# A change to a kernel

A Trainium2 kernel in raw Bass. Each change is traced through the code before it is run; then its result is given, and at the end why.

## The inputs

From the reference program:

~~~python
kernel_name = 'mk_adaln_d2_jaxref_r8_f47d68'
~~~

The reference program's inputs, by name, type and shape:

~~~text
L0_attn_x: float32 [8, 512, 128]
L0_attn_w_in: float32 [256, 128]
L0_attn_b_in: float32 [256]
L0_attn_w_out: float32 [128, 128]
L0_attn_b_out: float32 [128]
L0_attn_m_in_w: float32 [512, 128]
L0_attn_conv_w: float32 [256, 1, 4]
L0_attn_conv_b: float32 [256]
L0_attn_xproj_w: float32 [40, 256]
L0_attn_dt_w: float32 [256, 8]
L0_attn_dt_b: float32 [256]
L0_attn_A_log: float32 [256, 16]
L0_attn_Dp: float32 [256]
L0_attn_m_out_w: float32 [128, 256]
L0_ffn_wg: float32 [128, 8]
L0_ffn_W1: float32 [8, 128, 512]
L0_ffn_b1: float32 [8, 512]
L0_ffn_W2: float32 [8, 512, 128]
L0_ffn_b2: float32 [8, 128]
L0_c: float32 [8, 128]
L0_wmod: float32 [128, 768]
L1_attn_W_qkv: float32 [384, 128]
L1_attn_W_o: float32 [128, 128]
L1_ffn_router_weight: float32 [16, 128]
L1_ffn_e_bias: float32 [16]
L1_ffn_gate_w: float32 [16, 64, 128]
L1_ffn_up_w: float32 [16, 64, 128]
L1_ffn_down_w: float32 [16, 128, 64]
L1_ffn_sh_gate_w: float32 [128, 128]
L1_ffn_sh_up_w: float32 [128, 128]
L1_ffn_sh_down_w: float32 [128, 128]
L1_c: float32 [8, 128]
L1_wmod: float32 [128, 768]
~~~

## The kernel

This version passes the check below. Parts that the changes do not touch are left out, as marked.

~~~python
from contextlib import ExitStack
import concourse.bass as bass
from concourse import mybir
F32 = mybir.dt.float32
BF16 = mybir.dt.bfloat16
U32 = mybir.dt.uint32
ALU = mybir.AluOpType
ACT = mybir.ActivationFunctionType
AX = mybir.AxisListType
ds = bass.ds
P = 128
B = 8
T = 512
N = B * T
NT = N // P
# ... lines 16 to 20 left out
UNITS = 2 * B
XW = T + PAD
EPS = 1e-5
PACK1 = dict(ident=P, center=P, mean=P, eps=1, pick=32, c0=B, c1=B, wmod0=6 * P, wmod1=6 * P,
# ... lines 25 to 32 left out
OFF1, WIDTH1 = offsets(PACK1)
# ... lines 34 to 48 left out
RC = E1 * I1 // P
FC = RC + 1
ROUTED_SCALE = 2.5
PACK4 = dict(router=E1, e_bias=E1, ramp16=E1, before=GROUPS * GROUPS, spread=RC * P, gate_w=FC * P, up_w=FC * P, down_w=FC * P)
OFF4, WIDTH4 = offsets(PACK4)
def setup_stage(nc, x, slots, pack1, W, xT, mod, convW, negA, sel, identb):
    w = lambda name: W[:, OFF1[name][0]:OFF1[name][1]]
    with ExitStack() as ctx:
        sb = lambda name, shape, dt=F32: ctx.enter_context(nc.sbuf_tensor(name, shape, dt))
        sem = lambda name: ctx.enter_context(nc.semaphore(name))
        xtok = sb("xtok", [P, NT, P])
        zeros = sb("zeros", [P, SLOT_TILES * P])
        silu_c = sb("silu_c", [P, 2 * B])
        gsign = sb("gsign", [P, 2, 2, B])
        gabs = sb("gabs", [P, 2, 2, B])
        xps = [ctx.enter_context(nc.psum_tensor(f"xps{i}", [P, 4 * P], F32)) for i in range(2)]
        mps = ctx.enter_context(nc.psum_tensor("mps", [P, 2 * 6 * B], F32))
        w_loaded, x_loaded = sem("w_loaded"), sem("x_loaded")
        xps_ready, xT_ready, silu_ready = sem("xps_ready"), sem("xT_ready"), sem("silu_ready")
        mps_ready, mod_step, conv_step, prepared = sem("mps_ready"), sem("mod_step"), sem("conv_step"), sem("prepared")
        zeroed = sem("zeroed")
        with nc.Block() as block:
            @block.sync
            def _(sp):
                sp.dma_start(W[:, :], pack1).then_inc(w_loaded, 16)
                sp.dma_start(xtok[:, :, :], x.rearrange("(n p) d -> p n d", p=P)).then_inc(x_loaded, 16)
            @block.tensor
            def _(pe):
                pe.wait_ge(w_loaded, 16)
                pe.wait_ge(x_loaded, 16)
                for i in range(NT // 4):
                    if i >= 2:
                        pe.wait_ge(xT_ready, i - 1)
                    for k in range(4):
                        last = nc.tensor.transpose(xps[i % 2][:, k * P:(k + 1) * P], xtok[:, 4 * i + k, :], w("ident"))
                    last.then_inc(xps_ready, 1)
                pe.wait_ge(silu_ready, 1)
                for layer in range(2):
                    wm = w(f"wmod{layer}")
                    for j in range(6):
                        col = (layer * 6 + j) * B
                        last = nc.tensor.matmul(mps[:, col:col + B], wm[:, j * P:(j + 1) * P],
                                                silu_c[:, layer * B:(layer + 1) * B], start=True, stop=True)
                last.then_inc(mps_ready, 1)
            @block.scalar
            def _(act):
                act.wait_ge(w_loaded, 16)
                nc.scalar.activation(silu_c[:, :], W[:, OFF1["c0"][0]:OFF1["c1"][1]], ACT.Silu).then_inc(silu_ready, 1)
                nc.scalar.activation(negA[:, :], w("a_log"), ACT.Exp).then_inc(prepared, 1)
                act.wait_ge(prepared, 1)
                nc.scalar.mul(negA[:, :], negA[:, :], -1.0).then_inc(prepared, 1)
                nc.scalar.copy(identb[:, :], w("ident")).then_inc(prepared, 1)
            @block.vector
            def _(dve):
                for i in range(NT // 4):
                    dve.wait_ge(xps_ready, i + 1)
                    nc.vector.tensor_copy(xT[:, i * 4 * P:(i + 1) * 4 * P], xps[i % 2][:, :]).then_inc(xT_ready, 1)
                dve.wait_ge(mps_ready, 1)
                nc.vector.tensor_copy(mod[:, :, :, :], mps[:, :].rearrange("p (l j b) -> p l j b", l=2, j=6)).then_inc(mod_step, 1)
                dve.wait_ge(mod_step, 1)
                scales = mod[:, :, :, :].rearrange("p l (h j) b -> p l h j b", h=2)
                for layer in range(2):
                    nc.vector.tensor_scalar(scales[:, layer, :, 1, :], scales[:, layer, :, 1, :], 1.0, None, ALU.add).then_inc(mod_step, 1)
                    gate = scales[:, layer, :, 2, :]
                    nc.vector.tensor_scalar(gsign[:, layer], gate, 0.0, 2.0, ALU.is_ge, ALU.mult).then_inc(mod_step, 1)
                    nc.vector.scalar_tensor_tensor(gabs[:, layer], gate, -1.0, gate, ALU.mult, ALU.max).then_inc(mod_step, 1)
                    dve.wait_ge(mod_step, 5 * layer + 4)
                    nc.vector.tensor_scalar(gabs[:, layer], gabs[:, layer], 0.25, None, ALU.max).then_inc(mod_step, 1)
                    dve.wait_ge(mod_step, 5 * layer + 5)
                    nc.vector.scalar_tensor_tensor(gate, gsign[:, layer], -1.0, gabs[:, layer], ALU.add, ALU.mult).then_inc(mod_step, 1)
            @block.gpsimd
            def _(pool):
                nc.gpsimd.memset(zeros[:, :], 0.0).then_inc(conv_step, 1)
                pool.wait_ge(conv_step, 1)
                pool.dma_start(slots[0:SLOT_TILES * P, :].rearrange("(p n) d -> p (n d)", p=P), zeros[:, :]).then_inc(zeroed, 16)
                pool.wait_ge(w_loaded, 16)
                for k in range(KC):
                    nc.gpsimd.tensor_tensor(convW[:, k, :], W[:, OFF1["m_in"][0]:OFF1["m_in"][0] + NCH * P],
                                            w("conv_w")[:, k * NCH * P:(k + 1) * NCH * P], ALU.mult).then_inc(conv_step, 1)
                nc.gpsimd.tensor_copy(sel[:, :, :], w("pick")[0:96, :].unsqueeze(2).to_broadcast([96, 32, P])).then_inc(conv_step, 1)
# ... lines 129 to 180 stand in the diff
        ps = [ctx.enter_context(nc.psum_tensor(f"xp_ps{i}", [P, T], F32)) for i in range(4)]
        sem = lambda name: ctx.enter_context(nc.semaphore(name))
        xp_ps_ready, xp_done, pad_done = sem("xp_ps_ready"), sem("xp_done"), sem("pad_done")
        with nc.Block() as block:
            @block.tensor
            def _(pe):
                with pe.Fori(0, B // 2) as i:
                    for k in range(4):
                        pe.wait_ge(xp_done, 4 * i + k + 1)
                        nc.tensor.matmul(ps[k][:, :], w("w_in")[:, (k % 2) * P:(k % 2 + 1) * P],
                                         hT[:, ds((2 * i + k // 2) * T, T)], start=True, stop=True).then_inc(xp_ps_ready, 1)
            @block.scalar
            def _(act):
                act.sem_inc(xp_done, 4)
                with act.Fori(0, B // 2) as i:
                    for k in range(4):
                        act.wait_ge(xp_ps_ready, 4 * i + k + 1)
                        src = ps[k][:, :] if k % 2 == 0 else ps[k][:, ::-1]
                        nc.scalar.activation(XP[:, ds((4 * i + k + 1) * XW + PAD, T)], src, ACT.Identity,
                                             bias=w("b_in")[:, k % 2:k % 2 + 1]).then_inc(xp_done, 1)
            @block.gpsimd
            def _(pool):
                nc.gpsimd.memset(XP[:, :].rearrange("p (u t) -> p u t", t=XW)[:, :, 0:PAD], 0.0).then_inc(pad_done, 1)
def mamba_stage(nc, W, XP, convW, negA, sel):
    w = lambda name: W[:, OFF1[name][0]:OFF1[name][1]]
    with ExitStack() as ctx:
        sb = lambda name, shape, dt=F32: ctx.enter_context(nc.sbuf_tensor(name, shape, dt))
        ps = lambda name: ctx.enter_context(nc.psum_tensor(name, [P, T], F32))
        sem = lambda name: ctx.enter_context(nc.semaphore(name))
        pre = sb("pre", [P, 4 * T])
        UZ = [sb(f"UZ{i}", [P, 4 * T]) for i in range(2)]
        xd = sb("xd", [P, T])
        ST = [sb(f"ST{i}", [96, T], BF16) for i in range(2)]
        r1 = sb("r1", [96, T])
        m1 = sb("m1", [96, T], BF16)
        xdt = sb("xdt", [P, NCH * T])
        ab = sb("ab", [P, NCH * T])
        DT = [sb(f"DT{i}", [P, NCH * T]) for i in range(2)]
        DU = [sb(f"DU{i}", [P, NCH * T]) for i in range(2)]
        CS = [sb(f"CS{i}", [P, T]) for i in range(4)]
        DA = [sb(f"DA{i}", [P, NCH * T]) for i in range(4)]
        DB = [sb(f"DB{i}", [P, NCH * T]) for i in range(2)]
        H = [sb(f"H{i}", [P, T]) for i in range(8)]
        PR = [sb(f"PR{i}", [P, T]) for i in range(8)]
        YZ = sb("YZ", [P, NCH * T])
        psB = [ps("psB0"), ps("psB1")]
        psC = [ps("psC0"), ps("psC1")]
        psY = [ps("psY0"), ps("psY1")]
        banks = [ps("pp0"), ps("pp1")]
        B_ready, C_ready, Y_done, pp_ready = sem("B_ready"), sem("C_ready"), sem("Y_done"), sem("pp_ready")
        pp_copied, silu_done, softplus_step, cs_ready, dA_ready = (
            sem("pp_copied"), sem("silu_done"), sem("softplus_step"), sem("cs_ready"), sem("dA_ready"))
        mult_done, scan_done, dt_ready, du_ready, fin_step, fin_done = (
            sem("mult_done"), sem("scan_done"), sem("dt_ready"), sem("du_ready"), sem("fin_step"), sem("fin_done"))
        prod_ready, rest_ready, split_step = sem("prod_ready"), sem("rest_ready"), sem("split_step")
        chunk = lambda t, c: t[:, c * T:(c + 1) * T]
        ORDER = (1, 2, 0, 3, 4, 5, 6, 7)
        place = lambda u, k: 0 if isinstance(u, int) and u == UNITS - 1 else ORDER.index(k)
        used = lambda u, k: 8 * u + 7 + place(u, k)
        bank = lambda u, k: banks[(k - 1 if u is None else 7 + place(u, k)) % 2]
        STEPS = {3: (1, 2), 5: (0,), 6: (3,), 7: (4,), 10: (5,), 11: (6,), 12: (7,)}
        def pe_step(pe, k, u, v, pv):
            pp = bank(u, k)
            if u is not None or k > 2:
                pe.wait_ge(pp_copied, (used(u, k) if u is not None else k - 1) - 1)
            if k == 0:
                pe.wait_ge(fin_done, u + 1)
                for c in range(NCH):
                    last = nc.tensor.matmul(pp[:, :], w("m_out")[:, c * P:(c + 1) * P], chunk(YZ, c), start=c == 0, stop=c == NCH - 1)
            elif k in (1, 2):
                for tap in range(KC):
                    last = nc.tensor.matmul(pp[:, :], convW[:, tap, (k - 1) * P:k * P], XP[:, ds((v + 1) * XW + tap, T)],
                                            start=tap == 0, stop=tap == KC - 1)
            elif k in (3, 4):
                last = nc.tensor.matmul(pp[:, :], w("m_in")[:, (k - 1) * P:k * P], XP[:, ds((v + 1) * XW + PAD, T)], start=True, stop=True)
            elif k == 5:
                pe.wait_ge(silu_done, v + 1)
                for c in range(NCH):
                    last = nc.tensor.matmul(pp[0:104, :], w("xproj")[:, c * 104:(c + 1) * 104], chunk(UZ[pv], c), start=c == 0, stop=c == NCH - 1)
            else:
# ... lines 261 to 271 left out
        def pe_turn(pe, u, p, more):
            for j in range(3, NS + 3):
# ... lines 274 to 282 left out
                for c in range(NCH):
# ... lines 284 to 287 left out
                    nc.tensor.matmul(psY[c][:, :], w("ident"), PR[n % 8][:, :],
                                     start=j == 3, stop=j == NS + 2).then_inc(Y_done, 1)
        def act_step(act, k, u, v, pv):
            pp = bank(u, k)
            act.wait_ge(pp_ready, used(u, k) + 1 if u is not None else k)
            if k == 0:
                nc.scalar.copy(XP[:, ds(u * XW + PAD, T)], pp[:, ::-1] if pv else pp[:, :]).then_inc(pp_copied, 1)
            elif k <= 4:
                if u is not None:
                    act.wait_ge(silu_done, v)
                if k <= 2:
                    nc.scalar.activation(chunk(pre, k - 1), pp[:, :], ACT.Identity, bias=w("conv_b")[:, k - 1:k]).then_inc(pp_copied, 1)
                else:
                    nc.scalar.activation(chunk(pre, k - 1), pp[:, :], ACT.Identity).then_inc(pp_copied, 1)
# ... lines 302 to 306 left out
            else:
                if u is not None:
                    act.wait_ge(dt_ready, v)
                nc.scalar.activation(chunk(xdt, k - 6), pp[:, :], ACT.Identity, bias=w("dt_b")[:, k - 6:k - 5]).then_inc(pp_copied, 1)
# ... lines 311 to 315 left out
            if k == 7:
# ... lines 317 to 319 left out
                nc.scalar.activation(ab[:, :], ab[:, :], ACT.Exp, scale=-1.0).then_inc(softplus_step, 1)
                act.wait_ge(softplus_step, 3 * v + 2)
                nc.scalar.activation(ab[:, :], ab[:, :], ACT.Ln, bias=1.0).then_inc(softplus_step, 1)
# ... lines 323 to 340 left out
        def act_da(act, g, s, p, first):
            for c in range(NCH):
                if not first:
                    act.wait_ge(scan_done, 2 * g + c - 7)
                nc.scalar.activation(chunk(DA[s % 4], c), chunk(DT[p], c), ACT.Exp, scale=negA[:, c * NS + s:c * NS + s + 1]).then_inc(dA_ready, 1)
        def dve_state(dve, g, s, p, first):
# ... lines 347 to 349 left out
            nc.vector.tensor_tensor(DB[s % 2][:, :].rearrange("p (c t) -> p c t", c=NCH),
                                    DU[p][:, :].rearrange("p (c t) -> p c t", c=NCH),
                                    psB[s % 2][:, :].unsqueeze(1).to_broadcast([P, NCH, T]), ALU.mult).then_inc(mult_done, 1)
            for c in range(NCH):
# ... lines 354 to 357 left out
                nc.vector.tensor_tensor_scan(H[(2 * s + c) % 8][:, :], chunk(DA[s % 4], c), chunk(DB[s % 2], c), 0.0,
                                             ALU.mult, ALU.add).then_inc(scan_done, 1)
        def dve_dt(dve, v, pv):
# ... lines 361 to 363 left out
            nc.vector.tensor_tensor(DU[pv][:, :], DT[pv][:, :], UZ[pv][:, 0:NCH * T], ALU.mult).then_inc(du_ready, 1)
        def dve_turn(dve, u, p, more):
# ... lines 366 to 378 left out
            for c in range(NCH):
                nc.vector.scalar_tensor_tensor(chunk(YZ, c), chunk(UZ[p], c), w("d_skip")[:, c:c + 1], psY[c][:, :],
                                               ALU.mult, ALU.add).then_inc(fin_step, 1)
            dve.wait_ge(fin_step, 2 * u + 4)
            nc.vector.tensor_tensor(YZ[:, :], YZ[:, :], UZ[p][:, NCH * T:], ALU.mult).then_inc(fin_done, 1)
        def pool_state(pool, g, s):
            for c in range(NCH):
# ... lines 386 to 390 left out
                nc.gpsimd.tensor_tensor(PR[(2 * s + c) % 8][:, :], H[(2 * s + c) % 8][:, :], CS[s % 4][:, :], ALU.mult).then_inc(prod_ready, 1)
        def pool_split_rest(pool, v, pv, copied):
            pool.wait_ge(pp_copied, copied)
# ... lines 394 to 408 left out
        with nc.Block() as block:
            @block.tensor
            def _(pe):
                pe.sem_inc(Y_done, 8)
# ... lines 413 to 417 left out
                with pe.Fori(0, B - 1) as i:
# ... lines 419 to 428 left out
            def _(act):
# ... lines 430 to 436 left out
                with act.Fori(0, B - 1) as i:
# ... lines 438 to 444 left out
            def _(dve):
                dve.sem_inc(fin_step, 2)
# ... lines 447 to 452 left out
                with dve.Fori(0, B - 1) as i:
# ... lines 454 to 458 left out
            def _(pool):
                pool.sem_inc(prod_ready, 8)
# ... lines 461 to 463 left out
                with pool.Fori(0, B - 1) as i:
# ... lines 465 to 468 left out
def mamba_outputs_stage(nc, W, XP, xT, gate):
    w = lambda name: W[:, OFF1[name][0]:OFF1[name][1]]
    with ExitStack() as ctx:
        ps = [ctx.enter_context(nc.psum_tensor(f"wo_ps{i}", [P, T], F32)) for i in range(2)]
        gated = [ctx.enter_context(nc.sbuf_tensor(f"wo_gated{i}", [P, T], F32)) for i in range(2)]
        sem = lambda name: ctx.enter_context(nc.semaphore(name))
        wo_ready, gated_ready, res_done = sem("wo_ready"), sem("gated_ready"), sem("res_done")
        with nc.Block() as block:
            @block.tensor
            def _(pe):
                with pe.Fori(0, B // 2) as i:
                    for u in range(2):
                        b = 2 * i + u
                        pe.wait_ge(gated_ready, b + 1)
                        nc.tensor.matmul(ps[u][:, :], w("w_out"), XP[:, ds((2 * b + 1) * XW + PAD, T)], start=True, stop=False)
                        nc.tensor.matmul(ps[u][:, :], w("w_out"), XP[:, ds((2 * b + 2) * XW + PAD, T)], start=False, stop=True).then_inc(wo_ready, 1)
            @block.vector
            def _(dve):
                dve.sem_inc(gated_ready, 2)
                with dve.Fori(0, B // 2) as i:
                    for u in range(2):
# ... lines 490 to 492 left out
                        nc.vector.tensor_scalar(gated[u][:, :], ps[u][:, :], w("b_out"), gate(b), ALU.add, ALU.mult).then_inc(gated_ready, 1)
            @block.gpsimd
            def _(pool):
                pool.sem_inc(res_done, 2)
                with pool.Fori(0, B // 2) as i:
                    for u in range(2):
                        b = 2 * i + u
                        pool.wait_ge(gated_ready, b + 3)
                        nc.gpsimd.tensor_tensor(xT[:, ds(b * T, T)], xT[:, ds(b * T, T)], gated[u][:, :], ALU.add).then_inc(res_done, 1)
def route_stage(nc, W, W2, pack2, hT, slots, cw, gather_at):
    w = lambda name: W2[:, OFF2[name][0]:OFF2[name][1]]
    with ExitStack() as ctx:
        sb = lambda name, shape, dt=F32: ctx.enter_context(nc.sbuf_tensor(name, shape, dt))
        sem = lambda name: ctx.enter_context(nc.semaphore(name))
# ... lines 507 to 513 left out
        psL = ctx.enter_context(nc.psum_tensor("psL", [P, NT, E0], F32))
        psP = ctx.enter_context(nc.psum_tensor("psP", [P, NT, E0], F32))
        psN = ctx.enter_context(nc.psum_tensor("psN", [P, NT, E0], F32))
        tps = [ctx.enter_context(nc.psum_tensor(f"tps{i}", [P, 4, P], F32)) for i in range(2)]
# ... lines 518 to 520 left out
        wide = lambda t: t[:, :].unsqueeze(2).to_broadcast([P, NT, E0])
        with nc.Block() as block:
# ... lines 523 to 526 left out
            def _(pe):
                pe.wait_ge(loaded, 16)
                for t in range(NT):
                    last = nc.tensor.matmul(psL[:, t, :], hT[:, t * P:(t + 1) * P], w("wg"), start=True, stop=True)
                last.then_inc(logits_ready, 1)
                for i in range(NT // 4):
                    if i >= 2:
                        pe.wait_ge(htok_ready, i - 1)
                    for k in range(4):
                        t = 4 * i + k
                        last = nc.tensor.transpose(tps[i % 2][:, k, :], hT[:, t * P:(t + 1) * P], W[:, 0:P])
# ... lines 538 to 550 left out
            def _(dve):
# ... lines 552 to 562 left out
                then(v.reciprocal(sm[:, :], sm[:, :]))
                then(v.tensor_tensor(sc[:, :, :], ex[:, :, :], wide(sm), ALU.mult))
                then(v.tensor_reduce(top[:, :], sc[:, :, :], AX.X, ALU.max))
                then(v.tensor_tensor(key[:, :, :], sc[:, :, :], wide(top), ALU.is_ge))
                then(v.tensor_tensor(key[:, :, :], key[:, :, :], w("ramp").unsqueeze(1).to_broadcast([P, NT, E0]), ALU.mult))
# ... lines 568 to 571 left out
                then(v.tensor_tensor_scan(incl[:, :, :].rearrange("p e t -> p (e t)"), w("not_first"),
                                          tot[:, :, :].rearrange("p e t -> p (e t)"), 0.0, ALU.mult, ALU.add))
                then(v.tensor_tensor(incl[:, :, :], incl[:, :, :], tot[:, :, :], ALU.subtract))
                then(v.tensor_tensor(pos[:, :, :], psP[:, :, :], incl[:, :, :].rearrange("p e t -> p t e"), ALU.add))
                then(v.tensor_tensor(pos[:, :, :], pos[:, :, :], oh[:, :, :], ALU.mult))
                then(v.tensor_reduce(rank[:, :], pos[:, :, :], AX.X, ALU.add))
                then(v.tensor_scalar(ok[:, :], rank[:, :], float(CAP), None, ALU.is_le))
                then(v.tensor_tensor(cw[:, :], top[:, :], ok[:, :], ALU.mult))
                then(v.tensor_scalar(slot[:, :], m8[:, :], float(-CAP), float(E0 * CAP - 1), ALU.mult, ALU.add))
                then(v.tensor_tensor(slot[:, :], slot[:, :], rank[:, :], ALU.add))
                then(v.tensor_tensor(send[:, :], slot[:, :], w("overflow"), ALU.subtract))
                then(v.tensor_tensor(send[:, :], send[:, :], ok[:, :], ALU.mult))
# ... lines 584 to 595 left out
def experts_stage(nc, W, W2, slots, results, w1, b1, w2):
# ... lines 597 to 599 left out
    with ExitStack() as ctx:
        sb = lambda name, shape, dt=F32: ctx.enter_context(nc.sbuf_tensor(name, shape, dt))
        sem = lambda name: ctx.enter_context(nc.semaphore(name))
# ... lines 603 to 609 left out
        tps = [ctx.enter_context(nc.psum_tensor(f"stp{i}", [P, 4, P], F32)) for i in range(2)]
        psH = [ctx.enter_context(nc.psum_tensor(f"psH{i}", [P, HALF], F32)) for i in range(4)]
        psO = [ctx.enter_context(nc.psum_tensor(f"psO{i}", [P, P], F32)) for i in range(2)]
# ... lines 613 to 620 left out
        with nc.Block() as block:
            @block.sync
            def _(sp):
                for i in range(4):
                    sp.dma_start(stok[:, cuts[i]:cuts[i + 1], :], src[:, cuts[i]:cuts[i + 1], :]).then_inc(s_loaded[i], 16)
                with sp.Fori(0, E0 // 2) as i:
                    for q in range(2):
                        e = 2 * i + q
                        sp.wait_ge(O_ready, RT * e + RT)
                        sp.dma_start(W1R[q][:, :], w1[ds(e * P, P), :]).then_inc(w_loaded[q], 16)
                        sp.dma_start(B1R[q][:, :], b1[ds(e * P, P), :]).then_inc(w_loaded[q], 16)
                        sp.dma_start(W2R[q][:, :, :], w2[ds(e * F0, F0), :].rearrange("(c p) d -> p c d", p=P)).then_inc(w_loaded[q], 16)
            @block.tensor
            def _(pe):
                pe.sem_inc(O_ready, 2 * RT)
                pe.sem_inc(H_ready, 8)
                for g, tiles in enumerate(groups):
# ... lines 638 to 641 left out
                    for k, t in enumerate(tiles):
                        if t in cuts:
                            pe.wait_ge(s_loaded[cuts.index(t)], 16)
                        last = nc.tensor.transpose(tps[g % 2][:, k, :], stok[:, t, :], W[:, 0:P])
                    last.then_inc(tps_ready, 1)
                pe.wait_ge(sT_ready, len(groups))
                with pe.Fori(0, E0 // 2) as i:
                    for q in range(2):
                        pe.wait_ge(w_loaded[q], 48 * i + 48)
                        for n, (at, wide) in enumerate(parts):
                            for f in range(NF):
                                k = 16 * i + 8 * q + 4 * n + f
                                pe.wait_ge(hs_ready, k + 1)
                                nc.tensor.matmul(psH[f][:, 0:wide], W1R[q][:, f * P:(f + 1) * P],
                                                 sT[:, ds((2 * i + q) * CAP + at, wide)], start=True, stop=True).then_inc(H_ready, 1)
# ... lines 657 to 666 left out
            def _(act):
                act.sem_inc(hs_ready, 4)
                with act.Fori(0, E0 // 2) as i:
                    for q in range(2):
                        act.wait_ge(O_ready, RT * (2 * i + q) + RT)
                        for n, (at, wide) in enumerate(parts):
                            for f in range(NF):
                                act.wait_ge(H_ready, 16 * i + 8 * q + 4 * n + f + 9)
                                nc.scalar.activation(hs[q][:, f, at:at + wide], psH[f][:, 0:wide], ACT.Gelu,
                                                     bias=B1R[q][:, f:f + 1]).then_inc(hs_ready, 1)
            @block.vector
            def _(dve):
# ... lines 679 to 682 left out
                dve.sem_inc(yt_ready, 2)
                with dve.Fori(0, E0 // 2) as i:
                    for q in range(2):
                        for r in range(RT):
                            rows = min(ROWS, CAP - r * ROWS)
                            dve.wait_ge(O_ready, RT * (2 * i + q) + r + 1 + 2 * RT)
                            nc.vector.tensor_tensor(yt[0:rows, ds(((2 * i + q) * RT + r) * P, P)], psO[r % 2][0:rows, :],
                                                    w("b2")[0:rows, ds((2 * i + q) * P, P)], ALU.add).then_inc(yt_ready, 1)
            @block.gpsimd
            def _(pool):
                with pool.Fori(0, E0 // 2) as i:
                    for q in range(2):
                        pool.wait_ge(yt_ready, RT * (2 * i + q + 1) + 2)
                        full = (RT - 1) * ROWS
                        pool.dma_start(results[ds((2 * i + q) * CAP, full), :].rearrange("(r p) d -> p r d", p=ROWS),
                                       yt[0:ROWS, ds((2 * i + q) * RT * P, (RT - 1) * P)].rearrange("p (r d) -> p r d", d=P)).then_inc(stored, 16)
                        pool.dma_start(results[ds((2 * i + q) * CAP + full, CAP - full), :],
                                       yt[0:CAP - full, ds(((2 * i + q) * RT + RT - 1) * P, P)]).then_inc(stored, 16)
                pool.wait_ge(stored, 32 * E0)
def combine_stage(nc, W, results, cw, gather_at, xT, gate):
    with ExitStack() as ctx:
        sb = lambda name, shape, dt=F32: ctx.enter_context(nc.sbuf_tensor(name, shape, dt))
        sem = lambda name: ctx.enter_context(nc.semaphore(name))
        gtok, scaled = sb("gtok", [P, NT, P]), sb("scaled", [P, NT, P])
        ps = [ctx.enter_context(nc.psum_tensor(f"gps{i}", [P, 4 * P], F32)) for i in range(2)]
        gathered = [sem(f"gathered{i}") for i in range(NT // 4)]
        scaled_ready, ps_ready, res_done = sem("scaled_ready"), sem("gps_ready"), sem("g_res_done")
        with nc.Block() as block:
# ... lines 711 to 716 left out
            def _(act):
                for t in range(NT):
                    if t % 4 == 0:
                        act.wait_ge(gathered[t // 4], 64)
                    nc.scalar.activation(scaled[:, t, :], gtok[:, t, :], ACT.Copy, scale=cw[:, t:t + 1]).then_inc(scaled_ready, 1)
            @block.tensor
            def _(pe):
                for i in range(NT // 4):
# ... lines 725 to 727 left out
                    for k in range(4):
                        last = nc.tensor.transpose(ps[i % 2][:, k * P:(k + 1) * P], scaled[:, 4 * i + k, :], W[:, 0:P])
                    last.then_inc(ps_ready, 1)
            @block.vector
            def _(dve):
                for i in range(NT // 4):
                    dve.wait_ge(ps_ready, i + 1)
                    x = xT[:, i * T:(i + 1) * T]
                    nc.vector.scalar_tensor_tensor(x, ps[i % 2][:, :], gate(i), x, ALU.mult, ALU.add).then_inc(res_done, 1)
def attention_stage(nc, W, pack3, scratch, m_scratch, hT, xT, identb, gate):
    w = lambda name: W3[:, OFF3[name][0]:OFF3[name][1]]
    ident = W[:, 0:P]
# ... lines 740 to 744 left out
    with ExitStack() as ctx:
        sb = lambda name, shape, dt=F32: ctx.enter_context(nc.sbuf_tensor("a_" + name, shape, dt))
        ps = lambda name: ctx.enter_context(nc.psum_tensor("a_" + name, [P, T], F32))
        sem = lambda name: ctx.enter_context(nc.semaphore("a_" + name))
# ... lines 749 to 763 left out
        psM = [ps("psM0"), ps("psM1")]
        psS = [ps(f"psS{i}") for i in range(4)]
        psO, mb = ps("psO"), ps("mb")
# ... lines 767 to 794 left out
        def turns(eng, body):
            with eng.Fori(0, 3) as i:
# ... lines 797 to 802 left out
        def pe_use(pe, name, n, t2, p1):
            if n is not None:
                pe.wait_ge(mb_used, n)
            if name[0] in "qk":
                last = nc.tensor.matmul(mb[:, :], w("w" + name), hT[:, ds(t2 * T, T)], start=True, stop=True)
# ... lines 808 to 810 left out
            elif name[0] == "G":
                for j in range(QT):
                    last = nc.tensor.transpose(mb[:, j * P:(j + 1) * P], OT[int(name[1]) % 2][:, j * P:(j + 1) * P], ident)
# ... lines 814 to 817 left out
            elif name == "F":
                for j in range(QT):
                    last = nc.tensor.transpose(mb[:, j * P:(j + 1) * P], OTK[:, j, :], ident)
# ... lines 821 to 899 left out
        def act_exps(act, t, p, k):
            for u in range(5):
# ... lines 902 to 907 left out
                nc.scalar.activation(PT[k % 2][u][:, :], psS[(5 * k + u) % 4][:, :], ACT.Exp, scale=DK ** -0.5).then_inc(E_done, 1)
# ... lines 909 to 915 left out
        def act_turn(act, c):
            for slot in range(1, 9):
# ... lines 918 to 921 left out
                if slot == 2 and c.more_m:
                    act.wait_ge(mb_ready, 9 if isinstance(c.t, int) and c.t == 0 else v_used(c.t))
                    nc.scalar.copy(HB[:, :], hT[:, ds((c.t + 1) * T, T)]).then_inc(hb_ready, 1)
# ... lines 925 to 940 left out
        def dve_maxima(dve, n0, t1, half, a, b):
# ... lines 942 to 947 left out
            if b == NG:
# ... lines 949 to 952 left out
                v.tensor_scalar(NR[:, :, :], MX[:, :, hs], -1.0, None, ALU.mult).then_inc(m_step, 1)
# ... lines 954 to 961 left out
        def dve_use(dve, name, n, t, t2, p1):
            dve.wait_ge(mb_ready, n + 1)
            v = nc.vector
            if name[0] in "qk":
# ... lines 966 to 970 left out
                v.tensor_tensor((TB if swap else TA)[:, :], mb[:, :], w("sin" if swap else "cos"), ALU.mult).then_inc(mb_used, 1)
            elif name == "V":
                v.tensor_copy(VA[p1][:, :, :, 0:DK], mb[:, :].rearrange("p (i h r) -> p i h r", i=QT, r=DK)).then_inc(mb_used, 1)
            elif name[0] == "G":
                g = int(name[1])
                o = mb[:, :].rearrange("p (j c r) -> p j c r", j=QT, c=4)
                v.reciprocal(rec[:, :, :], o[:, :, :, DK]).then_inc(x_done, 1)
                dve.wait_ge(x_done, 5 * t + g + 1)
                v.tensor_tensor(OTK[:, :, 32 * g:32 * g + 32].rearrange("p j (c r) -> p j c r", c=4), o[:, :, :, 0:DK],
                                rec[:, :, :].unsqueeze(3).to_broadcast([P, QT, 4, DK]), ALU.mult).then_inc(mb_used, 1)
# ... lines 981 to 988 left out
            else:
                x = xT[:, ds(t * T, T)]
                v.scalar_tensor_tensor(x, mb[:, :], gate(t), x, ALU.mult, ALU.add).then_inc(mb_used, 1)
        def dve_turn(dve, c):
# ... lines 993 to 1003 left out
            for name in TAIL:
                use(name)
                if name == "G3":
                    dve.sem_inc(x_done, 1)
# ... lines 1008 to 1037 left out
        with nc.Block() as block:
# ... lines 1039 to 1079 left out
            def _(act):
# ... lines 1081 to 1083 left out
                nc.scalar.copy(HB[:, :], hT[:, 0:T]).then_inc(hb_ready, 1)
# ... lines 1085 to 1117 left out
def group_route_stage(nc, W4, pack4, hT, identb, spread, cT):
    w = lambda name: W4[:, OFF4[name][0]:OFF4[name][1]]
    with ExitStack() as ctx:
        sb = lambda name, shape, dt=F32: ctx.enter_context(nc.sbuf_tensor("g_" + name, shape, dt))
        sem = lambda name: ctx.enter_context(nc.semaphore("g_" + name))
# ... lines 1123 to 1129 left out
        psL = ctx.enter_context(nc.psum_tensor("g_psL", [P, NT, E1], F32))
        cps = [ctx.enter_context(nc.psum_tensor(f"g_cps{i}", [48, T], BF16)) for i in range(2)]
        loaded, logits_ready, scores_ready, step, cps_ready, cT_ready, spread_ready = (
            sem(n) for n in ("loaded", "logits_ready", "scores_ready", "step", "cps_ready", "cT_ready", "spread_ready"))
        experts = lambda t: t[:, :].unsqueeze(2).to_broadcast([P, NT, E1])
        STEPS = 51
        with nc.Block() as block:
# ... lines 1137 to 1140 left out
            def _(pe):
                pe.wait_ge(loaded, 16)
                for t in range(NT):
                    last = nc.tensor.matmul(psL[:, t, :], hT[:, t * P:(t + 1) * P], w("router"), start=True, stop=True)
# ... lines 1145 to 1163 left out
            def _(dve):
# ... lines 1165 to 1172 left out
                then(v.tensor_tensor(sc[:, :, :], scores[:, :, :], w("e_bias").unsqueeze(1).to_broadcast([P, NT, E1]), ALU.add))
# ... lines 1174 to 1183 left out
                own = gs[:, :, :].unsqueeze(3).to_broadcast(shape)
                other = gs[:, :, :].unsqueeze(2).to_broadcast(shape)
# ... lines 1186 to 1188 left out
                then(v.tensor_tensor(ge[:, :, :, :], ge[:, :, :, :], lower.unsqueeze(1).to_broadcast(shape), ALU.mult))
# ... lines 1190 to 1192 left out
                then(v.tensor_tensor(masked[:, :, :].rearrange("p t (g e) -> p t g e", g=GROUPS), g4,
                                     grank[:, :, :].unsqueeze(3).to_broadcast([P, NT, GROUPS, E1 // GROUPS]), ALU.mult))
                for k in range(TOP_K):
                    then(v.tensor_reduce(best[:, :], masked[:, :, :], AX.X, ALU.max))
                    then(v.tensor_tensor(key[:, :, :], masked[:, :, :], experts(best), ALU.is_ge))
                    then(v.tensor_tensor(key[:, :, :], key[:, :, :], w("ramp16").unsqueeze(1).to_broadcast([P, NT, E1]), ALU.mult))
                    then(v.tensor_reduce(m[:, :], key[:, :, :], AX.X, ALU.max))
                    if k == 0:
                        then(v.tensor_tensor(chosen[:, :, :], key[:, :, :], experts(m), ALU.is_equal))
                        then(v.scalar_tensor_tensor(masked[:, :, :], chosen[:, :, :], -3e38, masked[:, :, :], ALU.mult, ALU.add))
                    else:
                        then(v.tensor_tensor(oh[:, :, :], key[:, :, :], experts(m), ALU.is_equal))
                        then(v.tensor_tensor(chosen[:, :, :], chosen[:, :, :], oh[:, :, :], ALU.add))
                        if k < TOP_K - 1:
                            then(v.scalar_tensor_tensor(masked[:, :, :], oh[:, :, :], -3e38, masked[:, :, :], ALU.mult, ALU.add))
                then(v.tensor_tensor(chosen[:, :, :], chosen[:, :, :], scores[:, :, :], ALU.mult))
                then(v.tensor_reduce(m[:, :], chosen[:, :, :], AX.X, ALU.add))
                then(v.tensor_scalar(m[:, :], m[:, :], 1e-20, None, ALU.add))
                then(v.reciprocal(m[:, :], m[:, :]))
                then(v.tensor_tensor(chosen[:, :, :], chosen[:, :, :], experts(m), ALU.mult))
                then(v.tensor_scalar(chosen[:, :, :], chosen[:, :, :], ROUTED_SCALE, None, ALU.mult))
# ... lines 1214 to 1217 left out
def group_experts_stage(nc, W4, hT, spread, cT, xT, gate):
    w = lambda name: W4[:, OFF4[name][0]:OFF4[name][1]]
    with ExitStack() as ctx:
        sb = lambda name, n: [ctx.enter_context(nc.sbuf_tensor(f"f_{name}{i}", [P, T], F32)) for i in range(n)]
        ps = lambda name, n: [ctx.enter_context(nc.psum_tensor(f"f_{name}{i}", [P, T], F32)) for i in range(n)]
        sem = lambda name: ctx.enter_context(nc.semaphore("f_" + name))
        SG, HU, HC = sb("SG", 2), sb("HU", 2), sb("HC", 3)
        psG, psU, psC, psY = ps("psG", 2), ps("psU", 2), ps("psC", 2), ps("psY", 2)
# ... lines 1226 to 1228 left out
        with nc.Block() as block:
            @block.tensor
            def _(pe):
                pe.sem_inc(D_done, 3)
                with pe.Fori(0, B // 2) as i:
                    for q in range(2):
                        b = 2 * i + q
                        h = hT[:, ds(b * T, T)]
                        for c in range(FC + LAG):
# ... lines 1238 to 1245 left out
                            if c < RC:
                                nc.tensor.matmul(psC[c % 2][:, :], spread[:, c * P:(c + 1) * P], cT[:, ds(b * T, T)], start=True, stop=True).then_inc(C_ready, 1)
# ... lines 1248 to 1255 left out
            def _(act):
                act.sem_inc(SG_ready, 2)
                with act.Fori(0, B // 2) as i:
# ... lines 1259 to 1265 left out
            def _(dve):
                dve.sem_inc(HU_ready, 2)
                dve.sem_inc(HC_ready, 2)
                dve.sem_inc(x_done, 2)
                with dve.Fori(0, B // 2) as i:
                    for q in range(2):
                        b = 2 * i + q
                        for c in range(FC):
# ... lines 1274 to 1277 left out
                            nc.vector.tensor_tensor(HU[r][:, :], SG[r][:, :], psU[r][:, :], ALU.mult).then_inc(HU_ready, 1)
                            dve.wait_ge(HU_ready, n + 3)
                            dve.wait_ge(D_done, n + 1)
                            if c < RC:
                                dve.wait_ge(C_ready, RC * b + c + 1)
                                nc.vector.tensor_tensor(HC[(FC * q + c) % 3][:, :], HU[r][:, :], psC[c % 2][:, :], ALU.mult).then_inc(HC_ready, 1)
# ... lines 1284 to 1286 left out
                        x = xT[:, ds(b * T, T)]
                        nc.vector.scalar_tensor_tensor(x, psY[q][:, :], gate(b), x, ALU.mult, ALU.add).then_inc(x_done, 1)
def output_stage(nc, W, xT, out):
    w = lambda name: W[:, OFF1[name][0]:OFF1[name][1]]
    with ExitStack() as ctx:
        ps = [ctx.enter_context(nc.psum_tensor(f"out_ps{i}", [P, 4 * P], F32)) for i in range(2)]
        tok = ctx.enter_context(nc.sbuf_tensor("out_tok", [P, NT, P], F32))
        sem = lambda name: ctx.enter_context(nc.semaphore(name))
        out_ps_ready, tok_ready, stored = sem("out_ps_ready"), sem("tok_ready"), sem("stored")
        o = out.rearrange("(n p) d -> p n d", p=P)
        with nc.Block() as block:
            @block.tensor
            def _(pe):
                for i in range(NT // 4):
                    if i >= 2:
                        pe.wait_ge(tok_ready, i - 1)
                    for k in range(4):
                        t = 4 * i + k
                        last = nc.tensor.transpose(ps[i % 2][:, k * P:(k + 1) * P], xT[:, t * P:(t + 1) * P], w("ident"))
                    last.then_inc(out_ps_ready, 1)
            @block.vector
            def _(dve):
                for i in range(NT // 4):
                    dve.wait_ge(out_ps_ready, i + 1)
                    nc.vector.tensor_copy(tok[:, 4 * i:4 * i + 4, :], ps[i % 2][:, :].rearrange("p (k d) -> p k d", k=4)).then_inc(tok_ready, 1)
# ... lines 1312 to 1317 left out
def program(nc, ins, out):
    with ExitStack() as ctx:
        sb = lambda name, shape, dt=F32: ctx.enter_context(nc.sbuf_tensor(name, shape, dt))
        W = sb("W", [P, WIDTH1])
        xT = sb("xT", [P, N])
        mod = sb("mod", [P, 2, 6, B])
        modv = lambda layer, j: (lambda b: mod[:, layer, j, :][:, ds(b, 1)])
        identb = sb("identb", [P, P], BF16)
        with ExitStack() as mamba:
            msb = lambda name, shape, dt=F32: mamba.enter_context(nc.sbuf_tensor(name, shape, dt))
# ... lines 1328 to 1331 left out
            setup_stage(nc, ins["x"], ins["slots"], ins["pack1"], W, xT, mod, convW, negA, sel, identb)
            with nc.sbuf_tensor("hT0", [P, N], F32) as hT:
                layernorm_stage(nc, "ln0", W, xT, hT, modv(0, 1), modv(0, 0))
                mamba_inputs_stage(nc, W, hT, XP)
            mamba_stage(nc, W, XP, convW, negA, sel)
            mamba_outputs_stage(nc, W, XP, xT, modv(0, 2))
        slots, results = ins["slots"], ins["results"]
        with ExitStack() as moe:
            msb = lambda name, shape, dt=F32: moe.enter_context(nc.sbuf_tensor(name, shape, dt))
            W2, cw, gather_at = msb("W2", [P, WIDTH2]), msb("cw", [P, NT]), msb("gather_at", [P, NT], U32)
            with nc.sbuf_tensor("hT1", [P, N], F32) as hT:
                layernorm_stage(nc, "ln1", W, xT, hT, modv(0, 4), modv(0, 3))
                route_stage(nc, W, W2, ins["pack2"], hT, slots, cw, gather_at)
            experts_stage(nc, W, W2, slots, results, ins["w1"], ins["b1"], ins["w2"])
            combine_stage(nc, W, results, cw, gather_at, xT, modv(0, 5))
        with nc.sbuf_tensor("hT2", [P, N], F32) as hT:
            layernorm_stage(nc, "ln2", W, xT, hT, modv(1, 1), modv(1, 0))
            attention_stage(nc, W, ins["pack3"], ins["scratch"], ins["m_scratch"], hT, xT, identb, modv(1, 2))
        with ExitStack() as ffn:
            fsb = lambda name, shape, dt=F32: ffn.enter_context(nc.sbuf_tensor(name, shape, dt))
            W4, hT = fsb("W4", [P, WIDTH4]), fsb("hT3", [P, N])
            spread, cT = fsb("spread", [48, RC * P], BF16), fsb("cT", [48, N], BF16)
            layernorm_stage(nc, "ln3", W, xT, hT, modv(1, 4), modv(1, 3))
            group_route_stage(nc, W4, ins["pack4"], hT, identb, spread, cT)
            group_experts_stage(nc, W4, hT, spread, cT, xT, modv(1, 5))
        output_stage(nc, W, xT, out)
def kernel(**inputs):
# ... lines 1359 to 1366 left out
    part["ident"], part["center"] = eye, eye - f(1 / P)
    part["mean"], part["eps"] = np.full((P, P), 1 / P, f), np.full((P, 1), EPS, f)
# ... lines 1369 to 1428 left out
    return r.results[0]["out"].reshape(B, T, P)
~~~

## The check

Each version is built for the chip and then run in the instruction-level simulator with its race detector on. The run must end, and the outputs must be finite and agree with the reference within bounds. A version can fail by a data race, a semaphore race, a deadlock, NaN or inf, wrong values, a read of memory that it has not written, or a refusal by the build. The simulator fills memory that was never written with NaN and refuses most reads of bytes that still belong to an earlier tile.

## Change 1, to the kernel above

~~~diff
--- before.py
+++ after.py
@@ -129,52 +129,67 @@
                 pool.wait_ge(zeroed, 16)
 def layernorm_stage(nc, tag, W, xT, hT, scale, shift):
     center = W[:, OFF1["center"][0]:OFF1["center"][1]]
-    mean = W[:, OFF1["mean"][0]:OFF1["mean"][1]]
+    mean = W[:, OFF1["mean"][0]:OFF1["mean"][0] + 1]
     eps = W[:, OFF1["eps"][0]:OFF1["eps"][1]]
+    ident = W[:, OFF1["ident"][0]:OFF1["ident"][1]]
     with ExitStack() as ctx:
-        sb = lambda name: [ctx.enter_context(nc.sbuf_tensor(f"{tag}_{name}{i}", [P, T], F32)) for i in range(2)]
-        ps = lambda name: [ctx.enter_context(nc.psum_tensor(f"{tag}_{name}{i}", [P, T], F32)) for i in range(2)]
         sem = lambda name: ctx.enter_context(nc.semaphore(f"{tag}_{name}"))
-        sq, sd, rs, xn = sb("sq"), sb("sd"), sb("rs"), sb("xn")
-        xc, var = ps("xc"), ps("var")
-        xc_ready, sq_ready, var_ready, sd_ready = sem("xc_ready"), sem("sq_ready"), sem("var_ready"), sem("sd_ready")
-        rs_ready, xn_ready, h_ready = sem("rs_ready"), sem("xn_ready"), sem("h_ready")
+        sq = [ctx.enter_context(nc.sbuf_tensor(f"{tag}_sq{i}", [P, T], F32)) for i in range(2)]
+        sd, rs = (ctx.enter_context(nc.sbuf_tensor(f"{tag}_{name}", [P, NT], F32)) for name in ("sd", "rs"))
+        xc = [ctx.enter_context(nc.psum_tensor(f"{tag}_xc{i}", [P, T], F32)) for i in range(4)]
+        rb = [ctx.enter_context(nc.psum_tensor(f"{tag}_rb{i}", [P, T], F32)) for i in range(2)]
+        var = ctx.enter_context(nc.psum_tensor(f"{tag}_var", [P, NT], F32))
+        xc_ready, sq_ready, copied, var_ready, sd_ready = (
+            sem("xc_ready"), sem("sq_ready"), sem("copied"), sem("var_ready"), sem("sd_ready"))
+        rs_ready, rb_ready, scaled, h_ready = sem("rs_ready"), sem("rb_ready"), sem("scaled"), sem("h_ready")
+        tile = lambda t, b: t[:, b * T:(b + 1) * T]
         with nc.Block() as block:
             @block.tensor
             def _(pe):
-                with pe.Fori(0, B // 2) as i:
-                    for u in range(2):
-                        pe.wait_ge(xn_ready, 2 * i + u + 1)
-                        nc.tensor.matmul(xc[u][:, :], center, xT[:, ds((2 * i + u) * T, T)], start=True, stop=True).then_inc(xc_ready, 1)
-                    for u in range(2):
-                        pe.wait_ge(sq_ready, 2 * i + u + 1)
-                        nc.tensor.matmul(var[u][:, :], mean, sq[u][:, :], start=True, stop=True).then_inc(var_ready, 1)
+                for b in range(B + 2):
+                    if b < B:
+                        if b >= 4:
+                            pe.wait_ge(copied, b - 3)
+                        nc.tensor.matmul(xc[b % 4][:, :], center, tile(xT, b), start=True, stop=True).then_inc(xc_ready, 1)
+                    if b >= 2:
+                        pe.wait_ge(sq_ready, b - 1)
+                        for k in range(4):
+                            t = 4 * (b - 2) + k
+                            last = nc.tensor.matmul(var[:, t:t + 1], sq[b % 2][:, k * P:(k + 1) * P], mean, start=True, stop=True)
+                        last.then_inc(var_ready, 1)
+                pe.wait_ge(rs_ready, 1)
+                for b in range(B):
+                    if b >= 2:
+                        pe.wait_ge(scaled, b - 1)
+                    for k in range(4):
+                        t = 4 * b + k
+                        last = nc.tensor.matmul(rb[b % 2][:, k * P:(k + 1) * P], rs[:, t:t + 1].to_broadcast([P, P]), ident,
+                                                start=True, stop=True)
+                    last.then_inc(rb_ready, 1)
             @block.scalar
             def _(act):
-                act.sem_inc(h_ready, 2)
-                with act.Fori(0, B // 2) as i:
-                    for u in range(2):
-                        act.wait_ge(xc_ready, 2 * i + u + 1)
-                        nc.scalar.activation(sq[u][:, :], xc[u][:, :], ACT.Square).then_inc(sq_ready, 1)
-                    for u in range(2):
-                        act.wait_ge(var_ready, 2 * i + u + 1)
-                        act.wait_ge(xn_ready, 2 * i + u + 1)
-                        nc.scalar.activation(sd[u][:, :], var[u][:, :], ACT.Sqrt, bias=eps).then_inc(sd_ready, 1)
-                    for u in range(2):
-                        act.wait_ge(xn_ready, 2 * i + u + 3)
-                        nc.scalar.activation(hT[:, ds((2 * i + u) * T, T)], xn[u][:, :], ACT.Identity,
-                                             bias=shift(2 * i + u), scale=scale(2 * i + u)).then_inc(h_ready, 1)
+                for b in range(B):
+                    act.wait_ge(copied, b + 1)
+                    if b >= 2:
+                        act.wait_ge(var_ready, b - 1)
+                    nc.scalar.activation(sq[b % 2][:, :], tile(hT, b), ACT.Square).then_inc(sq_ready, 1)
+                act.wait_ge(var_ready, B)
+                nc.scalar.activation(sd[:, :], var[:, :], ACT.Sqrt, bias=eps).then_inc(sd_ready, 1)
+                for b in range(B):
+                    act.wait_ge(scaled, b + 1)
+                    nc.scalar.activation(tile(hT, b), tile(hT, b), ACT.Identity, bias=shift(b)).then_inc(h_ready, 1)
             @block.vector
             def _(dve):
-                dve.sem_inc(xn_ready, 2)
-                with dve.Fori(0, B // 2) as i:
-                    for u in range(2):
-                        dve.wait_ge(sd_ready, 2 * i + u + 1)
-                        dve.wait_ge(xn_ready, 2 * i + u + 1)
-                        nc.vector.reciprocal(rs[u][:, :], sd[u][:, :]).then_inc(rs_ready, 1)
-                        dve.wait_ge(rs_ready, 2 * i + u + 1)
-                        dve.wait_ge(h_ready, 2 * i + u + 1)
-                        nc.vector.tensor_tensor(xn[u][:, :], xc[u][:, :], rs[u][:, :], ALU.mult).then_inc(xn_ready, 1)
+                for b in range(B):
+                    dve.wait_ge(xc_ready, b + 1)
+                    nc.vector.tensor_copy(tile(hT, b), xc[b % 4][:, :]).then_inc(copied, 1)
+                dve.wait_ge(sd_ready, 1)
+                nc.vector.reciprocal(rs[:, :], sd[:, :]).then_inc(rs_ready, 1)
+                dve.wait_ge(copied, B)
+                dve.wait_ge(sq_ready, B)
+                for b in range(B):
+                    dve.wait_ge(rb_ready, b + 1)
+                    nc.vector.scalar_tensor_tensor(tile(hT, b), tile(hT, b), scale(b), rb[b % 2][:, :], ALU.mult, ALU.mult).then_inc(scaled, 1)
 def mamba_inputs_stage(nc, W, hT, XP):
     w = lambda name: W[:, OFF1[name][0]:OFF1[name][1]]
     with ExitStack() as ctx:
~~~

### Trace

1. The diff has one hunk, all inside `layernorm_stage`, which runs four times (ln0 to ln3).
   - `mean` narrows from 128 columns of `W` to one; `ident` is a new slice of `W`.
   - SBUF: `sq` stays two [P,512] tiles; `sd` and `rs` become [P,32]; `xn` goes.
   - PSUM: `xc` grows to four [P,512] tensors, `rb` is two [P,512], `var` is one [P,32].
   - Semaphores: `xn_ready` goes; `copied`, `rb_ready` and `scaled` arrive; the `sem_inc` preloads go.
   - PE: a skewed loop over `B + 2` trips, then a loop of `rb` matmuls.
   - ACT: squares from `hT`, one Sqrt, then a shift in place.
   - DVE: copies `xc` to `hT`, one reciprocal, then a scale in place.

2. Do the tensors fit? PSUM has 8 banks of 2 KiB per partition. `xc` takes 4×2048 B and `rb` 2×2048 B. `var` takes 32×4 = 128 B and lies in a seventh bank. The stage's callers hold no PSUM tensor open, since the other stages open theirs in their own `ExitStack`. SBUF shrinks: the old eight [P,512] tiles become two plus 256 B. Names carry `{tag}_`, so nothing repeats across the four calls.

3. PE first loop.
   - Trips 0 to 3 write `xc[0..3]` with no wait; the banks are fresh in this block.
   - Trip 4 has `pe.wait_ge(copied, b - 3)`, that is 1, so the copy of tile 0 out of bank 0 has completed. Trip 7 waits for 4, tile 3, bank 3.
   - From trip 2, `pe.wait_ge(sq_ready, b - 1)`: trip 2 waits for 1 and reads `sq[0]`, the square of tile 0. Trip 9 waits for 8 and reads `sq[1]`, tile 7.
   - Columns `t = 4 * (b - 2) + k` run 0 to 31, so all of `var` is written.

4. Is the `var` matmul oriented correctly? A matmul gives `lhsT.T @ rhs`. `lhsT` is `sq[...]` with channels on partitions and 128 tokens in columns; `rhs` is `mean`, 128×1, each 1/128. The output is [128 tokens, 1], the variance of each token. The narrowed slice begins at `OFF1["mean"][0]`, and `part["mean"]` is filled with `1 / P`, so column 0 suffices. Both operands are fp32 in SBUF and the output is fp32 in PSUM.

5. Does `start=True` on each column spoil earlier columns of that bank? The Trainium skill's PSUM page states that a first matmul clears the written bits of the bank and leaves the data alone. Every column is a complete one-matmul group, with nothing accumulated later. The values survive, and the same holds for the four 128-column pieces of each `rb` bank.

6. ACT first loop.
   - `act.wait_ge(copied, b + 1)` makes tile b of `hT` written before Square reads it.
   - Reuse of `sq[b % 2]`: at b=2 the wait is `var_ready` ≥ 1, posted by the last of the four matmuls that read tile 0. The TensorE page states that matmuls start and end in program order, so that increment covers all four. At b=7 the wait is 6, covering tile 5, which used `sq[1]`.

7. Can these loops lock? PE trip 2 issues xc 2, then needs sq 0, which needs copy 0, which needs xc 0. ACT's square 2 needs var of tile 0, issued in PE trip 2. PE trip 4 needs copy 0 and square 2; square 2 needs copy 2 and `var_ready` 1, both from earlier trips. PE trips 8 and 9 need squares 6 and 7; square 7 needs `var_ready` 6, posted in trip 7. DVE copies need only `xc_ready`, posted through 8. No cycle appears.

8. The middle chain. ACT waits `var_ready` ≥ 8, the final count, so it reads the `var` bank after the last PE write to it. It computes sqrt(var + eps) into `sd`, with `eps` a [P,1] operand. DVE waits `sd_ready` ≥ 1, writes `rs`, and posts `rs_ready`; PE waits on that before the `rb` loop. PE does not touch the `var` bank again, so no bank is shared at that moment.

9. Is the broadcast correct? `lhsT` is `rs[:, t:t+1].to_broadcast([P, P])`: K is 128 tokens, and all M columns are equal. `rhs` is the identity. out[m, n] = sum over k of rs[k]·I[k, n] = rs[n], so each channel partition gets the reciprocal for token n of tile t. Piece k of batch b uses t = 4b+k, and column t of `rs` came from piece k of batch b in step 3. The indices agree.

10. Is a step-0 stationary operand legal? The partition dimension still comes from dim 0 with a one-row step, as the SBUF page asks; the step of 0 lies in the free dimension. The column-step range on the TensorE page concerns fast weight load, is given for non-fp32 data, and includes 0. The Trainium skill does not otherwise treat a step-0 stationary operand, so some doubt about the builder stays.

11. `rb` reuse. PE at b=2 waits `scaled` ≥ 1, posted when DVE finishes reading `rb[0]`; at b=7 it waits for 6, tile 5, bank 1. DVE at b waits `rb_ready` ≥ b+1, on the last of four in-order matmuls. While DVE reads one bank, PE writes the other, so no same-bank pair overlaps.

12. In-place updates of `hT`. DVE waits `copied` ≥ 8 for its own writes, and `sq_ready` ≥ 8 so ACT has finished reading. ACT then waits `scaled` ≥ b+1 before it reads and overwrites tile b. DVE never touches tile b again in this block.

13. Operand checks for the last two operations. `scalar_tensor_tensor` reads `hT` (SBUF), `scale(b)` as a [P,1] SBUF scalar, and `rb` (PSUM): one PSUM tensor input, which the PSUM page allows. The Identity activation has a [P,1] bias. `scale(b)` with a Python integer goes through `ds(b, 1)`, the same kind of call as `gate(i)` under a Python range in `combine_stage`. The value is xc·scale·rs + shift, equal to the removed xn·scale + shift. `mod` was completed in the setup block.

14. Removed preloads: `h_ready` had 2 and `xn_ready` had 2. No remaining wait subtracts such an offset; every new threshold counts from 0, as traced. `h_ready` is now only incremented. The following stages read `hT` after this block ends, as they did when the last `h_ready` increments had no wait. Each semaphore has one incrementing engine, so no wait can be met by a mix of sources.

15. Every suspicion closes. The riskiest new access is the in-place rewrite of `hT` by DVE while ACT's squares read it; `dve.wait_ge(sq_ready, B)` closes it. Next is bank reuse in `xc`, closed by `pe.wait_ge(copied, b - 3)`. The residual doubt is acceptance of the step-0 `lhsT`. The forecast is a pass.

Verdict before the run: it passes the check (chance of passing: 90 in 100).

### Result

The version passed the check.

## Why change 1 passed

A near version failed with a data race:

~~~text
PsumBankConflict: PSUM bank conflict (core 0): Activation READ(ln0_xc0) and the earlier DVE READ(ln0_xc0) both use PSUM bank 0, partitions 0-31, and nothing orders them: the earlier instruction is DVE instruction #20 and engine Activation is only synchronized with DVE instructions through #19.
Prior Instruction I-323 : DVE TensorCopy wait:S[ln0_xc_ready]>=1 out=[dt.float32@hT0_set:[[4096, 128], [1, 512]]] in=[dt.float32@ln0_xc0_set:[[512, 128], [1, 512]]]  update:S[ln0_copied]++1
[cut]
~~~

From that version to this one:

~~~diff
--- before.py
+++ after.py
@@ -151,5 +151,4 @@
                         if b >= 4:
                             pe.wait_ge(copied, b - 3)
-                            pe.wait_ge(sq_ready, b - 3)
                         nc.tensor.matmul(xc[b % 4][:, :], center, tile(xT, b), start=True, stop=True).then_inc(xc_ready, 1)
                     if b >= 2:
@@ -171,8 +170,8 @@
             def _(act):
                 for b in range(B):
-                    act.wait_ge(xc_ready, b + 1)
+                    act.wait_ge(copied, b + 1)
                     if b >= 2:
                         act.wait_ge(var_ready, b - 1)
-                    nc.scalar.activation(sq[b % 2][:, :], xc[b % 4][:, :], ACT.Square).then_inc(sq_ready, 1)
+                    nc.scalar.activation(sq[b % 2][:, :], tile(hT, b), ACT.Square).then_inc(sq_ready, 1)
                 act.wait_ge(var_ready, B)
                 nc.scalar.activation(sd[:, :], var[:, :], ACT.Sqrt, bias=eps).then_inc(sd_ready, 1)
@@ -188,4 +187,5 @@
                 nc.vector.reciprocal(rs[:, :], sd[:, :]).then_inc(rs_ready, 1)
                 dve.wait_ge(copied, B)
+                dve.wait_ge(sq_ready, B)
                 for b in range(B):
                     dve.wait_ge(rb_ready, b + 1)
~~~

The easiest place to break is the use of each `xc` bank by ACT and DVE. After a tile's centring matmul, DVE copies `xc[b % 4]` to `hT` and ACT needs the same values for the square.

In the near version both engines waited on `xc_ready` and both read `xc`; ACT also waited on `var_ready` from tile 2, but neither waited on the other before reading a tile's bank. The message reports Activation READ(ln0_xc0) against the DVE TensorCopy I-323, which waits for `ln0_xc_ready` >= 1, on bank 0 with nothing ordering them. The Activation's own entry is cut; it is likely the Square of tile 0. The deciding rule is in the message and on the Trainium skill's PSUM page: two engines on one bank and quadrant collide, reads against reads included.

Here ACT runs `act.wait_ge(copied, b + 1)` and squares `tile(hT, b)`, so only DVE reads `xc`. Therefore `pe.wait_ge(copied, b - 3)` alone guards bank reuse, and the dropped `pe.wait_ge(sq_ready, b - 3)` is not needed.

The moved read creates a new hazard: DVE later rewrites `hT` in place. `dve.wait_ge(sq_ready, B)` states that order. The chain through `var_ready` and `sd_ready` also implies it, so whether the checker needs the extra wait is not run.

The trace in hindsight. The forecast was right. Step 6 decided it, by noting that `copied` precedes a Square that reads `hT`, but it used this only to show that `hT` was written. No step asks whether ACT and DVE could read one `xc` bank together, which is what the near version failed on; step 15 ranks the in-place rewrite of `hT` first, and `xc` appears there only as PE's reuse of a bank. The reasons are sound but miss that point. The pass settles step 10's doubt for the build and the simulator: the step-0 `rs[:, t:t+1].to_broadcast([P, P])` is accepted as a stationary operand. It settles nothing about that operand on the chip.

To carry over. When two engines consume one matmul result, check whether both read the same PSUM bank with no wait between them, since two reads also collide; if one is moved to an SBUF copy, check its wait on the copy and the order before that copy is overwritten.
